# A change to a kernel

A Trainium2 kernel in raw Bass. Each change is traced through the code before it is run; then its result is given, and at the end why.

## The inputs

From the reference program:

~~~python
kernel_name = 'mk_seq_preln_d1_jaxref_r8_9f6566'
~~~

The reference program's inputs, by name, type and shape:

~~~text
L0_attn_x: float32 [16, 512, 128]
L0_attn_Wq: float32 [128, 128]
L0_attn_Wk: float32 [128, 128]
L0_attn_Wv: float32 [128, 128]
L0_attn_Wp: float32 [128, 128]
L0_attn_bp: float32 [128]
L0_attn_conv_w: float32 [128, 3]
L0_attn_conv_b: float32 [128]
L0_ffn_Wr: float32 [128, 64]
L0_ffn_br: float32 [64]
L0_ffn_Wup: float32 [64, 128, 32]
L0_ffn_bup: float32 [64, 32]
L0_ffn_Wgate: float32 [64, 128, 32]
L0_ffn_bgate: float32 [64, 32]
L0_ffn_Wdown: float32 [64, 32, 128]
L0_ffn_bdown: float32 [64, 128]
~~~

## The kernel

This version passes the check below. Parts that the changes do not touch are left out, as marked.

~~~python
from contextlib import ExitStack
import concourse.bass as bass
from concourse import mybir
F32 = mybir.dt.float32
F32R = mybir.dt.float32r
I32 = mybir.dt.int32
ALU = mybir.AluOpType
ACT = mybir.ActivationFunctionType
AX_X = mybir.AxisListType.X
P = 128
BATCH, SEQ = 16, 512
TOK = BATCH * SEQ
TT = SEQ // P
NT = TOK // P
HEADS, HD = 16, 8
E, H = 64, 32
CH = E * H // P
EPC = P // H
GROUP, KEEP = 64, 16
NG = TOK // GROUP
BUDGET = NG * KEEP
HALF = TOK // 2
HB = BATCH // 2
# ... lines 24 to 33 left out
RUN = 256
WG = 2 * RUN // GROUP
ROUND = float(1 << 23)
ABOVE = 1e6
C_ID, C_BLOCK, C_ONES, C_PAIR, C_IOTA, C_TRI, C_HEAD, C_SEL = 0, 128, 256, 384, 512, 640, 704, 720
# ... lines 39 to 41 left out
ONE = 1
# ... lines 43 to 81 left out
def attention_phase(nc, x, wqT, wkvT, wpT, bp, cst, par, xres, st):
    sems = []
    with ExitStack() as ctx:
        def sb(name, shape, dt=F32):
            return ctx.enter_context(nc.sbuf_tensor(name, shape, dt))
        def sb2(name, shape, dt=F32):
            return [sb(f"{name}{u}", shape, dt) for u in range(2)]
        def ps2(name, shape):
            return [ctx.enter_context(nc.psum_tensor(f"{name}{u}", shape, F32)) for u in range(2)]
        def sem(name):
            sems.append(ctx.enter_context(nc.semaphore(name)))
            return sems[-1]
# ... lines 94 to 124 left out
        psQ = ps2("psQ", [P, SEQ])
# ... lines 126 to 209 left out
        def _(pe):
            pe.wait_ge(w_in, ONE + 64)
            def turn_rows(i, u):
                pe.wait_ge(xn_ready[u], ONE + TT * i + TT)
                pe.wait_ge(y_ready[u], ONE + i)
                for j in range(TT):
                    mm = pe.transpose(psT[u][:, j * P:(j + 1) * P], xn[u][:, j, :], cst[:, C_ID:C_ID + P])
# ... lines 217 to 222 left out
            def key_value(i, u):
                pe.wait_ge(at_ready[u], ONE + i)
                for j in range(TT):
                    mm = pe.matmul(psKV[u][:, j, :], xnT[u][:, 1 + j * P:1 + (j + 1) * P], wkv_sb[:, :],
                                   start=True, stop=True)
                mm.then_inc(kv_ps[u], 1)
            def states(i, u):
                pe.wait_ge(k_ready[u], ONE + i + 1)
                pe.wait_ge(kv_act[u], ONE + 3 * i + 3)
                for j in range(TT):
                    mm = pe.matmul(psKV[u][:, 0, 0:P + 1], kk[u][:, j, :], v1[u][:, j, :],
                                   start=(j == 0), stop=(j == TT - 1))
                mm.then_inc(kvs_ps[u], 1)
            def attend(i, u):
                pe.wait_ge(kvs_ready[u], ONE + 2 * i + 2)
                pe.wait_ge(q_ready[u], ONE + i + 1)
                for j in range(TT):
                    mm = pe.matmul(psKV[u][:, j, 0:P + HEADS], qT[u][:, j * P:(j + 1) * P], kvs[u][:, :],
                                   start=True, stop=True)
                mm.then_inc(at_ps[u], 1)
            def turn_attention(i, u):
                pe.wait_ge(at_ready[u], ONE + i + 1)
                for j in range(TT):
                    mm = pe.transpose(psT[u][:, j * P:(j + 1) * P], att[u][:, j, :], cst[:, C_ID:C_ID + P])
                mm.then_inc(aT_ps[u], 1)
            def project(i, u):
                pe.wait_ge(y_ready[u], ONE + i + 1)
                for j in range(TT):
                    mm = pe.matmul(psQ[u][:, j * P:(j + 1) * P], yT[u][:, j * P:(j + 1) * P], wp_sb[:, :],
                                   start=False, stop=(j == TT - 1))
                mm.then_inc(o_ps[u], 1)
# ... lines 254 to 272 left out
        def _(dve):
# ... lines 274 to 282 left out
            def normalise(i, u):
# ... lines 284 to 291 left out
                for j in range(TT):
                    dve.tensor_scalar(xn[u][:, j, :], xres[:, bass.ds(t0 + j, 1), :], stat[u][:, 0, j:j + 1],
                                      stat[u][:, 1, j:j + 1], ALU.subtract, ALU.mult).then_inc(xn_ready[u], 1)
# ... lines 295 to 368 left out
def router_phase(nc, wr, br, cst, par, xres, st, xH, xL, score, xsave):
    sems = []
    with ExitStack() as ctx:
        def sb(name, shape, dt=F32):
            return ctx.enter_context(nc.sbuf_tensor(name, shape, dt))
        def sb2(name, shape, dt=F32):
            return [sb(f"{name}{u}", shape, dt) for u in range(2)]
        def ps2(name, shape):
            return [ctx.enter_context(nc.psum_tensor(f"{name}{u}", shape, F32)) for u in range(2)]
        def sem(name):
            sems.append(ctx.enter_context(nc.semaphore(name)))
            return sems[-1]
# ... lines 381 to 400 left out
        psS = ps2("r_psS", [P, TT // 2, P])
# ... lines 402 to 431 left out
        def _(act):
# ... lines 433 to 435 left out
            def slot(ahead, front, back):
# ... lines 437 to 449 left out
                if back:
# ... lines 451 to 453 left out
                    for r in range(2):
                        act.activation(dst[:, :, r, :], psS[u][r * E:(r + 1) * E, :, :],
# ... lines 456 to 458 left out
        def _(pool):
            with pool.Fori(0, HB) as i:
                for u in range(2):
                    pool.wait_ge(xH_ready[u], ONE + i + 1)
                    at = bass.ds((i + u * HB) * SEQ, SEQ)
                    pool.tensor_tensor(xL[:, at], xT[u][:, :], xH[:, at].bitcast(F32),
                                       ALU.subtract).then_inc(xL_ready[u], 1)
        @block.tensor
        def _(pe):
            pe.wait_ge(w_in, ONE + 32)
            def slot(ahead, front, back):
                if front:
# ... lines 471 to 473 left out
                    for j in range(TT):
                        mm = pe.matmul(psR[u][:, j, :], xT[u][:, j * P:(j + 1) * P], wr_sb[:, :],
                                       start=True, stop=True)
                    mm.then_inc(lg_ps[u], 1)
                if ahead:
# ... lines 479 to 481 left out
                    for j in range(TT):
                        mm = pe.transpose(psT[u][:, j * P:(j + 1) * P], xn[u][:, j, :], cst[:, C_ID:C_ID + P])
                    mm.then_inc(xT_ps[u], 1)
                if back:
# ... lines 486 to 488 left out
                    for j in range(0, TT, 2):
                        mm = pe.transpose(psS[u][:, j // 2, :], pr[u][:, j:j + 2, :].rearrange("p a e -> p (a e)"),
                                          cst[:, C_ID:C_ID + P])
                    mm.then_inc(pT_ps[u], 1)
            run_slots(pe, slot)
        @block.vector
        def _(dve):
# ... lines 496 to 500 left out
            def normalise(i, u):
# ... lines 502 to 509 left out
                for j in range(TT):
                    dve.tensor_scalar(xn[u][:, j, :], xres[:, bass.ds(t0 + j, 1), :], stat[u][:, 0, j:j + 1],
                                      stat[u][:, 1, j:j + 1], ALU.subtract, ALU.mult).then_inc(xn_ready[u], 1)
            def shift(i, u):
                dve.wait_ge(lg_ps[u], ONE + i + 1)
                dve.wait_ge(lc_done[u], ONE + i)
                dve.tensor_tensor(lg[u][:, :, :], psR[u][:, :, :],
                                  br_sb[:, :].unsqueeze(1).broadcast_to([P, TT, E]),
                                  ALU.add).then_inc(lg_done[u], 1)
                dve.wait_ge(lg_done[u], ONE + i + 1)
                dve.tensor_reduce(mx[u][:, :], lg[u][:, :, :], AX_X, ALU.max).then_inc(mx_done[u], 1)
                dve.wait_ge(mx_done[u], ONE + i + 1)
                dve.wait_ge(ex_done[u], ONE + i)
                dve.tensor_tensor(lc[u][:, :, :], lg[u][:, :, :],
                                  mx[u][:, :].unsqueeze(2).broadcast_to([P, TT, E]),
                                  ALU.subtract).then_inc(lc_done[u], 1)
            def scale(i, u):
                dve.wait_ge(ex_done[u], ONE + i + 1)
                dve.wait_ge(rs_done[u], ONE + i)
                dve.tensor_reduce(sm[u][:, :], ex[u][:, :, :], AX_X, ALU.add).then_inc(sm_done[u], 1)
# ... lines 530 to 534 left out
                dve.tensor_tensor(pr[u][:, :, :], ex[u][:, :, :],
                                  rs[u][:, :].unsqueeze(2).broadcast_to([P, TT, E]),
# ... lines 537 to 545 left out
def merge_steps(first, last):
    steps = []
    block = 2 * first
    while block <= last:
# ... lines 550 to 559 left out
def approach(dve, out, here, ago, count, count_ago, goal, tmp, sem, tally):
    num, den, move, cap = tmp
    dve.wait_ge(sem, ONE + tally.total)
    dve.tensor_tensor(den, count_ago, count, ALU.subtract).then_inc(sem, tally.one())
    if isinstance(goal, float):
        dve.tensor_scalar(num, count, goal, None, ALU.subtract).then_inc(sem, tally.one())
    else:
        dve.tensor_tensor(num, count, goal, ALU.subtract).then_inc(sem, tally.one())
    dve.tensor_tensor(move, here, ago, ALU.subtract).then_inc(sem, tally.one())
    dve.tensor_scalar(cap, here, 0.2, None, ALU.mult).then_inc(sem, tally.one())
    dve.wait_ge(sem, ONE + tally.total)
    dve.scalar_tensor_tensor(den, den, 0.0, den, ALU.is_equal, ALU.add).then_inc(sem, tally.one())
    dve.tensor_tensor(move, move, num, ALU.mult).then_inc(sem, tally.one())
    dve.wait_ge(sem, ONE + tally.total)
    dve.reciprocal(den, den).then_inc(sem, tally.one())
    dve.wait_ge(sem, ONE + tally.total)
    dve.tensor_tensor(move, move, den, ALU.mult).then_inc(sem, tally.one())
    dve.wait_ge(sem, ONE + tally.total)
    dve.tensor_tensor(move, move, cap, ALU.min).then_inc(sem, tally.one())
    dve.wait_ge(sem, ONE + tally.total)
    dve.scalar_tensor_tensor(move, cap, -1.0, move, ALU.mult, ALU.max).then_inc(sem, tally.one())
    dve.wait_ge(sem, ONE + tally.total)
    dve.tensor_tensor(out, here, move, ALU.add).then_inc(sem, tally.one())
class Tally:
    def __init__(self):
        self.total = 0
    def one(self):
        self.total += 1
        return 1
def sort_step(dve, src, dst, step, sem, tally):
# ... lines 590 to 599 left out
    dve.wait_ge(sem, ONE + tally.total)
    dve.tensor_tensor(o0, i0, i1, ALU.max).then_inc(sem, tally.one())
    dve.tensor_tensor(o1, i0, i1, ALU.min).then_inc(sem, tally.one())
def routing_phase(nc, wupT, wgateT, wdn, bdn, sel, cst, score, wU, wG, wD, selR, bdR, onesR, w_stage, bd_stage):
    sems = []
    with ExitStack() as ctx:
        def sb(name, shape, dt=F32):
            return ctx.enter_context(nc.sbuf_tensor(name, shape, dt))
        def sem(name):
            sems.append(ctx.enter_context(nc.semaphore(name)))
            return sems[-1]
        bufs = [sb("sort0", [P, HALF]), sb("sort1", [P, HALF])]
# ... lines 612 to 628 left out
        first = sb("first", [P, 1])
        inside = sb("inside", [P, 1])
        seen = sb("seen", [P, 1])
        pads = sb("pads", [P, 1])
        padrow = sb("padrow", [P, RUN])
        missed = sb("missed", [P, 6])
        miss_all = sb("miss_all", [1, 1], I32)
# ... lines 636 to 643 stand in the diff
        M = sb("M", [E, NG])
        cand = sb("cand", [E, 1], I32)
        dec = sb("dec", [E, 1], I32)
        cnt = sb("cnt", [E, 1])
        junk = sb("junk", [E, NG])
        gt = sb("gt", [E, NG])
        eqg = sb("eqg", [E, NG])
        left = sb("left", [E, 1])
        cum = sb("cum", [E, NG])
        pos = sb("pos", [E, NG])
        tot = sb("tot", [E, NG])
        take = sb("take", [E, NG])
        kept = sb("kept", [E, NG])
        big = sb("big", [E, NG])
        mins = sb("mins", [E, NG])
        lim = sb("lim", [E, 2])
        lim2 = sb("lim2", [P, 2])
        reach = sb("reach", [P, 2])
        excess = sb("excess", [1, 1], I32)
        same = sb("same", [P, 1])
        above = sb("above", [P, 1])
        other = sb("other", [P, 1])
        before = sb("before", [P, 1])
        room = sb("room", [P, 1])
        psC = ctx.enter_context(nc.psum_tensor("psC", [E, 1], F32))
        psA = ctx.enter_context(nc.psum_tensor("psA", [E, NG], F32))
        psB = ctx.enter_context(nc.psum_tensor("psB", [E, NG], F32))
# ... lines 671 to 676 stand in the diff
        level_counted = sem("level_counted")
        level_ps = sem("level_ps")
        limits_counted = sem("limits_counted")
        limits_ps = sem("limits_ps")
        groups_ready = sem("groups_ready")
        groups_ps = sem("groups_ps")
# ... lines 683 to 688 stand in the diff
        dec_ready = sem("dec_ready")
        tie_in = sem("tie_in")
        tie_ps = sem("tie_ps")
        chain = sem("chain")
        lim_ready = sem("lim_ready")
# ... lines 694 to 699 stand in the diff
        w_low = sem("w_low")
        bd_zero = sem("bd_zero")
        start_semaphores(nc, sems)
        block = ctx.enter_context(nc.Block())
        @block.sync
        def _(sp):
            sp.dma_start(w_stage[:, :], wupT).then_inc(w_in[0], 16)
# ... lines 707 to 715 left out
        def _(pool):
            pool.memset(bdR[E:P, 1, :].bitcast(F32), 0.0).then_inc(bd_zero, 1)
            pool.wait_ge(bd_zero, ONE + 1)
            for n, w in enumerate((wU, wG, wD)):
                pool.wait_ge(w_high, ONE + n + 1)
                pool.tensor_tensor(w[:, 1, :], w_stage[:, :], w[:, 0, :].bitcast(F32),
                                   ALU.subtract).then_inc(w_low, 1)
            pool.wait_ge(w_high, ONE + 4)
            pool.wait_ge(w_low, ONE + 3)
            pool.tensor_tensor(bdR[0:E, 1, :], bd_stage[0:E, :], bdR[0:E, 0, :].bitcast(F32),
                               ALU.subtract).then_inc(w_low, 1)
        @block.scalar
        def _(act):
            for n, w in enumerate((wU, wG, wD)):
                act.wait_ge(w_in[n], ONE + 16)
                act.activation(w[:, 0, :], w_stage[:, :], ACT.Copy).then_inc(w_high, 1)
            act.wait_ge(w_in[4], ONE + 32)
            act.activation(bdR[:, 0, :], bd_stage[:, :], ACT.Copy).then_inc(w_high, 1)
# ... lines 734 to 740 stand in the diff
        def _(pe):
            ones = cst[0:E, C_ONES:C_ONES + E]
            for n in range(LEVEL_ROUNDS):
                pe.wait_ge(level_counted, ONE + n + 1)
                pe.matmul(psS[:, n:n + 1], cst[:, C_ONES:C_ONES + P], lcnt[:, n:n + 1],
                          start=True, stop=True).then_inc(level_ps, 1)
            for n in range(1 + ROUNDS):
                pe.wait_ge(limits_counted, ONE + 2 * n + 2)
                pe.matmul(psK[:, :], cst[:, C_PAIR:C_PAIR + P], hcnt[n][:, :],
                          start=True, stop=True).then_inc(limits_ps, 1)
                if n == 0:
# ... lines 752 to 768 stand in the diff
        @block.vector
        def _(dve):
            S0, S1 = bufs
            done = Tally()
            for n, guess in enumerate(LEVELS):
                dve.memset(level[:, n:n + 1], guess).then_inc(window, done.one())
                dve.memset(inv_level[:, n:n + 1], 1.0 / guess).then_inc(window, done.one())
            tmp1 = [t[:, 0:1] for t in (num, den, move, cap)]
            for n in range(LEVEL_ROUNDS):
                dve.wait_ge(window, ONE + done.total)
                dve.tensor_scalar(bufs[n % 2][:, 0:SAMPLE], score[:, 0:SAMPLE], level[:, n:n + 1], 0.0,
                                  ALU.is_ge, ALU.add, accum_out=lcnt[:, n:n + 1]).then_inc(level_counted, 1)
                if n:
                    dve.wait_ge(level_ps, ONE + n + 1)
                    dve.tensor_copy(lall[:, n - 1:n + 1], psS[:, n - 1:n + 1]).then_inc(window, done.one())
                    approach(dve, inv_level[:, n + 1:n + 2], inv_level[:, n:n + 1], inv_level[:, n - 1:n],
                             lall[:, n:n + 1], lall[:, n - 1:n], float(BUDGET * GROUP * SAMPLE // HALF),
                             tmp1, window, done)
                    if n + 1 < LEVEL_ROUNDS:
                        dve.wait_ge(window, ONE + done.total)
                        dve.reciprocal(level[:, n + 1:n + 2], inv_level[:, n + 1:n + 2]).then_inc(window, done.one())
            dve.wait_ge(window, ONE + done.total)
# ... lines 791 to 796 left out
            dve.wait_ge(window, ONE + done.total)
            dve.reciprocal(limit[1][:, :], inv[1][:, :]).then_inc(window, done.one())
            for r in range(1 + ROUNDS):
                here, then = limit[r + 1], ranks[r]
                dve.wait_ge(window, ONE + done.total)
                for c in range(2):
                    dve.tensor_scalar(bufs[c][:, :], score[:, :], here[:, c:c + 1], 0.0, ALU.is_ge, ALU.add,
                                      accum_out=hcnt[r][:, c:c + 1]).then_inc(limits_counted, 1)
                dve.wait_ge(limits_ps, ONE + r + 1)
                dve.tensor_copy(ranks[r + 1][:, :], psK[:, :]).then_inc(window, done.one())
                if r == 0:
                    dve.tensor_copy(then[:, 0:1], psK[:, 1:2]).then_inc(window, done.one())
                    dve.tensor_copy(then[:, 1:2], psK[:, 0:1]).then_inc(window, done.one())
                    dve.tensor_scalar(whole[:, 0:2], psK[:, :], 1.0 / GROUP, -63.0 / 128, ALU.mult,
                                      ALU.add).then_inc(window, done.one())
                    dve.tensor_scalar(whole[:, 2:4], psK[:, :], 1.0 / GROUP, 63.0 / 128, ALU.mult,
                                      ALU.add).then_inc(window, done.one())
                    dve.wait_ge(window, ONE + done.total)
                    dve.tensor_scalar(whole[:, :], whole[:, :], ROUND, None, ALU.add).then_inc(window, done.one())
                    dve.wait_ge(window, ONE + done.total)
                    dve.tensor_scalar(whole[:, :], whole[:, :], -ROUND, None, ALU.add).then_inc(groups_ready, 1)
                    dve.wait_ge(groups_ready, ONE + 1)
                    dve.tensor_scalar(must[:, 0:1], whole[:, 0:1], float(GROUP), -1.0, ALU.mult,
                                      ALU.add).then_inc(window, done.one())
                    dve.tensor_scalar(must[:, 1:2], whole[:, 3:4], float(GROUP), None,
                                      ALU.mult).then_inc(window, done.one())
                    dve.tensor_scalar(goal[:, 0:1], whole[:, 0:1], float(GROUP), -SLACK, ALU.mult,
                                      ALU.add).then_inc(window, done.one())
                    dve.tensor_scalar(goal[:, 1:2], whole[:, 3:4], float(GROUP), SLACK, ALU.mult,
                                      ALU.add).then_inc(window, done.one())
                    dve.tensor_scalar(empty[:, :], whole[:, 0:1], 0.0, 2.0, ALU.is_equal,
                                      ALU.mult).then_inc(window, done.one())
                    dve.wait_ge(window, ONE + done.total)
                    dve.tensor_scalar(must[:, 0:1], must[:, 0:1], 0.0, None, ALU.max).then_inc(window, done.one())
                    dve.tensor_scalar(goal[:, 0:1], goal[:, 0:1], 0.0, None, ALU.max).then_inc(window, done.one())
                if r < ROUNDS:
                    approach(dve, inv[r + 2][:, :], inv[r + 1][:, :], inv[r][:, :], ranks[r + 1][:, :], then[:, :],
                             goal[:, :], [t[:, :] for t in (num, den, move, cap)], window, done)
                    dve.wait_ge(window, ONE + done.total)
                    dve.reciprocal(limit[r + 2][:, :], inv[r + 2][:, :]).then_inc(window, done.one())
                if r == ROUNDS - 1:
                    dve.wait_ge(window, ONE + done.total)
# ... lines 839 to 842 left out
            dve.scalar_tensor_tensor(S0[:, :], score[:, :], top, score[:, :], ALU.is_lt,
                                     ALU.mult).then_inc(window, done.one())
            dve.tensor_scalar(first[:, :], psK[:, 0:1], 1.0 / GROUP, -63.0 / 128, ALU.mult,
                              ALU.add).then_inc(window, done.one())
            dve.wait_ge(window, ONE + done.total)
            for c in range(HALF // CHUNK):
                dve.max(runs[0][:, 8 * c:8 * c + 8], S0[:, c * CHUNK:(c + 1) * CHUNK]).then_inc(gathered, 1)
            dve.tensor_scalar(first[:, :], first[:, :], ROUND, None, ALU.add).then_inc(window, done.one())
            dve.memset(padrow[:, :], 0.0).then_inc(window, done.one())
            dve.wait_ge(window, ONE + done.total)
            dve.tensor_scalar(first[:, :], first[:, :], -ROUND, None, ALU.add).then_inc(window, done.one())
            dve.wait_ge(window, ONE + done.total)
            dve.scalar_tensor_tensor(pads[:, :], first[:, :], -float(GROUP), reached[:, 0:1], ALU.mult,
                                     ALU.add).then_inc(window, done.one())
            dve.wait_ge(window, ONE + done.total)
            dve.tensor_scalar(padrow[0:E, 0:GROUP], cst[0:E, C_IOTA:C_IOTA + GROUP], pads[0:E, :], ABOVE, ALU.is_lt,
                              ALU.mult).then_inc(window, done.one())
            dve.wait_ge(groups_ps, ONE + 1)
            dve.tensor_scalar(missed[:, 0:1], psQ[:, 1:2], float(BUDGET), None, ALU.is_gt).then_inc(missed_ready, 1)
            dve.tensor_scalar(missed[:, 1:2], psQ[:, 0:1], float(BUDGET), None, ALU.is_lt).then_inc(missed_ready, 1)
            dve.tensor_tensor(missed[:, 2:3], reached[:, 0:1], must[:, 0:1], ALU.is_gt).then_inc(missed_ready, 1)
            dve.tensor_tensor(missed[:, 3:4], reached[:, 1:2], must[:, 1:2], ALU.is_lt).then_inc(missed_ready, 1)
            dve.tensor_tensor(inside[:, :], hcnt[ROUNDS][:, 1:2], hcnt[ROUNDS][:, 0:1],
                              ALU.subtract).then_inc(window, done.one())
            dve.wait_ge(gathered, ONE + HALF // CHUNK)
            a, b = runs
            width, run = FOUND, 8
            for longest in (32, 128):
# ... lines 871 to 875 left out
                dve.wait_ge(window, ONE + done.total)
# ... lines 877 to 885 left out
            dve.wait_ge(window, ONE + done.total)
            dve.tensor_scalar(b[:, RUN:2 * RUN], a[:, 0:RUN], bottom, 0.0, ALU.is_ge, ALU.add,
                              accum_out=seen[:, :]).then_inc(window, done.one())
# ... lines 889 to 893 left out
            dve.wait_ge(window, ONE + done.total)
            dve.tensor_tensor(missed[:, 4:5], seen[:, :], inside[:, :], ALU.is_lt).then_inc(missed_ready, 1)
            dve.tensor_tensor(missed[:, 5:6], a[:, RUN - 1:RUN], bottom, ALU.is_ge).then_inc(missed_ready, 1)
            dve.tensor_copy(pair[0][:, 0:RUN], a[0:E, 0:RUN]).then_inc(window, done.one())
            dve.tensor_copy(pair[0][:, RUN:2 * RUN], a[E:P, 0:RUN]).then_inc(window, done.one())
            a, b = pair
            for step in [(2 * RUN, 0)] + halving_steps(RUN, GROUP):
                sort_step(dve, a[:, :], b[:, :], step, window, done)
                a, b = b, a
            dve.wait_ge(window, ONE + done.total)
# ... lines 904 to 926 stand in the diff
                src, dst = score, S0
                for step in merge_steps(1, HALF):
                    sort_step(dve, src[:, :], dst[:, :], step, sorted_, full)
                    src, dst = dst, S1 if dst is S0 else S0
                dve.wait_ge(sorted_, ONE + full.total)
                dve.tensor_copy(dst[E:P, :], src[0:E, :]).then_inc(sorted_, full.one())
                dve.tensor_copy(dst[0:E, :], src[E:P, :]).then_inc(sorted_, full.one())
                dve.wait_ge(sorted_, ONE + full.total)
                dve.tensor_tensor(src[0:E, :], src[0:E, :], dst[0:E, ::-1], ALU.max).then_inc(sorted_, full.one())
                dve.tensor_tensor(src[E:P, :], src[E:P, :], dst[E:P, ::-1], ALU.min).then_inc(sorted_, full.one())
                for step in halving_steps(HALF, GROUP):
                    sort_step(dve, src[:, :], dst[:, :], step, sorted_, full)
                    src, dst = dst, src
                dve.wait_ge(sorted_, ONE + full.total)
                g = src[:, :].rearrange("p (g r) -> p g r", r=GROUP)
                dve.tensor_reduce(gsum[:, :], g, AX_X, ALU.add).then_inc(sorted_, full.one())
                dve.tensor_reduce(gmin[:, :], g, AX_X, ALU.min).then_inc(sorted_, full.one())
                dve.wait_ge(sorted_, ONE + full.total)
                for half in range(2):
                    dve.tensor_copy(G[:, half * NG // 2:(half + 1) * NG // 2],
                                    gsum[half * E:(half + 1) * E, :]).then_inc(sorted_, full.one())
# ... lines 948 to 1001 stand in the diff
                                  accum_out=same[:, :]).then_inc(tied, 1)
                dve.tensor_scalar(S1[:, :], score[:, :], thr, 0.0, ALU.is_gt, ALU.add,
                                  accum_out=above[:, :]).then_inc(tied, 1)
                dve.memset(before[0:E, :], 0.0).then_inc(tied, 1)
                dve.wait_ge(tied, ONE + 3)
                dve.tensor_copy(before[E:P, :], same[0:E, :]).then_inc(tied, 1)
                dve.tensor_copy(other[E:P, :], above[0:E, :]).then_inc(tied, 1)
                dve.tensor_copy(other[0:E, :], above[E:P, :]).then_inc(tied, 1)
                dve.tensor_tensor(room[:, :], lim2[:, 1:2], above[:, :], ALU.subtract).then_inc(tied, 1)
                dve.wait_ge(tied, ONE + 7)
                dve.tensor_tensor(room[:, :], room[:, :], other[:, :], ALU.subtract).then_inc(tied, 1)
                dve.tensor_tensor_scan(S1[:, :], S0[:, :], S0[:, :], before[:, :], ALU.add,
                                       ALU.bypass).then_inc(tied, 1)
                dve.wait_ge(tied, ONE + 9)
                dve.scalar_tensor_tensor(S1[:, :], S1[:, :], room[:, :], S0[:, :], ALU.is_gt,
# ... lines 1017 to 1022 left out
            dve.scalar_tensor_tensor(score[:, :], score[:, :], thr, score[:, :], ALU.is_ge, ALU.mult)
def experts_phase(nc, out, xsave, par, cst, score, xH, xL, wU, wG, wD, selR, bdR, onesR):
    sems = []
    with ExitStack() as ctx:
        def sb(name, shape, dt=F32, side="left"):
            return ctx.enter_context(nc.sbuf_tensor(name, shape, dt, side=side))
        def sb2(name, shape, dt=F32):
            return [sb(f"{name}{u}", shape, dt) for u in range(2)]
        def ps2(name, shape):
            return [ctx.enter_context(nc.psum_tensor(f"{name}{u}", shape, F32)) for u in range(2)]
        def sem(name):
            sems.append(ctx.enter_context(nc.semaphore(name)))
            return sems[-1]
# ... lines 1036 to 1051 left out
        psO = ctx.enter_context(nc.psum_tensor("psO", [P, SEQ], F32))
        psT = ctx.enter_context(nc.psum_tensor("psT_e", [P, SEQ], F32))
        fs_high = sem2("fs_high")
        fs_ready = sem2("fs_ready")
        raw_in = [ctx.enter_context(nc.semaphore(f"raw_in{u}")) for u in range(2)]
        xr_in = [ctx.enter_context(nc.semaphore(f"xr_in{u}")) for u in range(2)]
# ... lines 1058 to 1079 left out
        block = ctx.enter_context(nc.Block())
# ... lines 1081 to 1090 left out
        def _(pool):
            with pool.Fori(0, HB) as i:
                for h in range(2):
# ... lines 1094 to 1099 left out
                    pool.tensor_tensor(fs[h][:, :], raw[h][:, :], cst[:, C_ONES:C_ONES + 1].broadcast_to([P, SEQ]),
                                       ALU.mult).then_inc(fs_high[h], 1)
                    pool.wait_ge(fs_high[h], ONE + i + 1)
                    pool.tensor_tensor(fs[h][E:P, :], raw[h][E:P, :], fs[h][E:P, :].bitcast(F32),
                                       ALU.subtract).then_inc(fs_ready[h], 1)
# ... lines 1105 to 1111 left out
        def back(i, g, k, first=False):
            if g >= k:
                return i, g - k
            return None if first else (i - 1, 2 * CH + g - k)
        def batch_before(i, h, first):
            if h:
                return i, 0
            return None if first else (i - 1, 1)
        @block.scalar
        def _(act):
# ... lines 1122 to 1136 left out
            def step(i, g, first):
                h, c = g // CH, g % CH
                before = batch_before(i, h, first)
# ... lines 1140 to 1142 left out
                if back(i, g, 2, first):
# ... lines 1144 to 1149 left out
        def _(pe):
# ... lines 1151 to 1176 left out
            def score_sums(i, h):
                pe.wait_ge(y_ready[1 - h], ONE + TT * (i + h))
                for j in range(TT):
                    mm = pe.matmul(psT[:, 2 * j:2 * j + 2], fs[h][:, j * P:(j + 1) * P], onesR[:, :],
                                   start=True, stop=True)
                mm.then_inc(den_ps[h], 1)
            def turn(i, h):
                pe.wait_ge(oT_ready[h], ONE + i + 1)
                pe.wait_ge(den_done[h], ONE + i + 1)
                for j in range(TT):
                    mm = pe.transpose(psT[:, j * P:(j + 1) * P], oT[h][:, j * P:(j + 1) * P], cst[:, C_ID:C_ID + P])
                mm.then_inc(oTT_ps[h], 1)
# ... lines 1189 to 1205 left out
        def _(dve):
# ... lines 1207 to 1221 left out
            def low_part(i, g):
# ... lines 1223 to 1225 left out
                dve.tensor_tensor(hidL[q][:, :], hid[p][:, :], hidH[q][:, :].bitcast(F32),
                                  ALU.subtract).then_inc(hidL_ready[q], 1)
# ... lines 1228 to 1260 left out
def build(nc, a, out):
    with ExitStack() as ctx:
        def sb(name, shape, dt=F32):
            return ctx.enter_context(nc.sbuf_tensor(name, shape, dt))
        cst = sb("cst", [P, C_SEL])
# ... lines 1266 to 1269 left out
        tables_in = ctx.enter_context(nc.semaphore("tables_in"))
        eps_set = ctx.enter_context(nc.semaphore("eps_set"))
        with nc.Block() as block:
            @block.sync
            def _(sp):
                sp.dma_start(cst[:, :], a["cst"][:, 0:C_SEL]).then_inc(tables_in, 16)
# ... lines 1276 to 1281 left out
        with nc.sbuf_tensor("xres", [P, NT, P], F32, side="right") as xres:
# ... lines 1283 to 1292 left out
        with (nc.sbuf_tensor("w_stage", [P, E * H], F32) as w_stage,
              nc.sbuf_tensor("bd_stage", [P, P], F32) as bd_stage):
# ... lines 1295 to 1342 left out
~~~

## The check

Each version is built for the chip and then run in the instruction-level simulator with its race detector on. The run must end, and the outputs must be finite and agree with the reference within bounds. A version can fail by a data race, a semaphore race, a deadlock, NaN or inf, wrong values, a read of memory that it has not written, or a refusal by the build. The simulator fills memory that was never written with NaN and refuses most reads of bytes that still belong to an earlier tile. The race detector takes semaphore waits and drains, with what follows from them, as order. Queue order serves between TensorE's matmuls and transposes, except in the row-tile case below; on another engine it does not order a compute instruction's write after an earlier compute instruction's read, whatever the distance. It also counts as data races, when nothing orders them, two engines on one PSUM bank and 32-partition quadrant, reads included; two matmuls from different row tiles of one tiling mode into one bank and quadrant; and two Pool instructions in which different Q7 cores both read or both write the same 16 partitions, the cores being counted from each operand's start partition. A wait on an engine's compute instruction covers its earlier compute instructions. Most reads of SBUF or PSUM bytes last written under another tensor's name are refused, padding included.

## Change 1, to the kernel above

~~~diff
--- before.py
+++ after.py
@@ -636,8 +636,18 @@
         pair = [sb("pair0", [E, 2 * RUN]), sb("pair1", [E, 2 * RUN])]
         wsum = sb("wsum", [E, WG])
         wmin = sb("wmin", [E, WG])
-        rel = sb("rel", [E, NG])
-        at = [sb(f"at{n}", [E, NG]) for n in range(2)]
+        spread_out = bufs[1][0:E, 0:E * WG].rearrange("p (e g) -> p e g", g=WG)
+        beats = [bufs[0][:, n * E * WG:(n + 1) * E * WG] for n in range(2)]
+        own = sb("own", [P, WG // 2])
+        higher = sb("higher", [P, WG // 2])
+        need = sb("need", [P, 1])
+        least = sb("least", [P, 1])
+        least_at = sb("least_at", [P, P])
+        lam = sb("lam", [P, 1])
+        wkept = sb("wkept", [E, WG])
+        wout = sb("wout", [E, WG])
+        nkept = sb("nkept", [E, 1])
+        wrong = sb("wrong", [1, 1])
         gsum = sb("gsum", [P, NG // 2])
         gmin = sb("gmin", [P, NG // 2])
         G = sb("G", [E, NG])
@@ -671,6 +681,7 @@
         psS = ctx.enter_context(nc.psum_tensor("psS", [P, LEVEL_ROUNDS], F32))
         psK = ctx.enter_context(nc.psum_tensor("psK", [P, 2], F32))
         psQ = ctx.enter_context(nc.psum_tensor("psQ", [P, 2], F32))
+        psW = ctx.enter_context(nc.psum_tensor("psW", [P, E * WG], F32))
         psX = ctx.enter_context(nc.psum_tensor("psX", [1, 1], F32))
         sorted_ = sem("sorted_")
         window = sem("window")
@@ -683,6 +694,14 @@
         missed_ready = sem("missed_ready")
         missed_ps = sem("missed_ps")
         gathered = sem("gathered")
+        spread_ready = sem("spread_ready")
+        spread_ps = sem("spread_ps")
+        least_ready = sem("least_ready")
+        least_ps = sem("least_ps")
+        nkept_ready = sem("nkept_ready")
+        nkept_ps = sem("nkept_ps")
+        flag_ready = sem("flag_ready")
+        full_lim = sem("full_lim")
         cand_ready = sem("cand_ready")
         cnt_ready = sem("cnt_ready")
         cnt_ps = sem("cnt_ps")
@@ -694,6 +713,7 @@
         lim_moved = sem("lim_moved")
         reach_ready = sem("reach_ready")
         reach_ps = sem("reach_ps")
+        excess_ready = sem("excess_ready")
         tied = sem("tied")
         w_in = [sem(f"w_in_{n}") for n in ("u", "g", "d", "s", "b")]
         w_high = sem("w_high")
@@ -734,7 +754,7 @@
             act.wait_ge(w_in[3], ONE + 16)
             act.activation(selR[:, :], w_stage[:, :], ACT.Copy).then_inc(w_high, 1)
             act.activation(onesR[:, :], cst[:, C_ONES:C_ONES + 2], ACT.Copy).then_inc(w_high, 1)
-            act.wait_ge(lim_ready, ONE + 2)
+            act.wait_ge(lim_ready, ONE + 1)
             act.activation(lim2[0:E, :], lim[:, :], ACT.Copy).then_inc(lim_moved, 1)
             act.activation(lim2[E:P, :], lim[:, :], ACT.Copy).then_inc(lim_moved, 1)
         @block.tensor
@@ -752,17 +772,27 @@
                     pe.wait_ge(groups_ready, ONE + 1)
                     pe.matmul(psQ[:, :], cst[0:E, C_ONES:C_ONES + P], whole[0:E, 1:3],
                               start=True, stop=True).then_inc(groups_ps, 1)
+            pe.wait_ge(spread_ready, ONE + 1)
+            pe.matmul(psW[:, :], cst[0:E, C_ONES:C_ONES + P], bufs[1][0:E, 0:E * WG],
+                      start=True, stop=True)
+            pe.matmul(psQ[:, 0:1], cst[0:E, C_ONES:C_ONES + P], first[0:E, :], start=True, stop=True).then_inc(spread_ps, 1)
             for n in range(6):
                 pe.wait_ge(missed_ready, ONE + n + 1)
-                mm = pe.matmul(psS[0:1, 0:1], cst[:, C_ONES:C_ONES + 1], missed[:, n:n + 1], start=n == 0, stop=n == 5)
-            mm.then_inc(missed_ps, 1)
-            for b in range(31):
-                pe.wait_ge(cnt_ready, ONE + b + 1)
-                pe.matmul(psC[:, :], ones, cnt[:, :], start=True, stop=True).then_inc(cnt_ps, 1)
-            pe.wait_ge(tie_in, ONE + 2)
-            pe.matmul(psC[:, :], ones, cnt[:, :], start=True, stop=True).then_inc(tie_ps, 1)
-            pe.matmul(psA[:, :], ones, eqg[:, :], start=True, stop=True).then_inc(tie_ps, 1)
-            pe.matmul(psB[:, :], cst[0:E, C_TRI:C_TRI + E], eqg[:, :], start=True, stop=True).then_inc(tie_ps, 1)
+                pe.matmul(psS[0:1, 0:1], cst[:, C_ONES:C_ONES + 1], missed[:, n:n + 1], start=n == 0, stop=n == 5)
+            pe.wait_ge(least_ready, ONE + 1)
+            pe.matmul(psW[:, 0:P], cst[:, C_ONES:C_ONES + P], least_at[:, :], start=True, stop=True).then_inc(least_ps, 1)
+            pe.wait_ge(nkept_ready, ONE + 1)
+            pe.matmul(psQ[0:1, 1:2], cst[0:E, C_ONES:C_ONES + 1], nkept[:, :], start=True, stop=True).then_inc(nkept_ps, 1)
+            pe.wait_ge(flag_ready, ONE + 1)
+            useless = pe.value_load(miss_all[:, :], min_val=0, max_val=P * HALF)
+            with pe.If(useless != 0):
+                for b in range(31):
+                    pe.wait_ge(cnt_ready, ONE + b + 1)
+                    pe.matmul(psC[:, :], ones, cnt[:, :], start=True, stop=True).then_inc(cnt_ps, 1)
+                pe.wait_ge(tie_in, ONE + 2)
+                pe.matmul(psC[:, :], ones, cnt[:, :], start=True, stop=True).then_inc(tie_ps, 1)
+                pe.matmul(psA[:, :], ones, eqg[:, :], start=True, stop=True).then_inc(tie_ps, 1)
+                pe.matmul(psB[:, :], cst[0:E, C_TRI:C_TRI + E], eqg[:, :], start=True, stop=True).then_inc(tie_ps, 1)
             pe.wait_ge(reach_ready, ONE + 2)
             pe.matmul(psX[:, :], cst[:, C_ONES:C_ONES + 1], reach[:, 0:1], start=True, stop=False)
             pe.matmul(psX[:, :], cst[:, C_ONES:C_ONES + 1], reach[:, 1:2], start=False, stop=True).then_inc(reach_ps, 1)
@@ -904,23 +934,49 @@
             g = a[:, :].rearrange("p (g r) -> p g r", r=GROUP)
             dve.tensor_reduce(wsum[:, :], g, AX_X, ALU.add).then_inc(window, done.one())
             dve.tensor_reduce(wmin[:, :], g, AX_X, ALU.min).then_inc(window, done.one())
-            dve.tensor_scalar(rel[:, :], cst[0:E, C_IOTA:C_IOTA + NG], first[0:E, :], None,
-                              ALU.subtract).then_inc(window, done.one())
-            dve.wait_ge(window, ONE + done.total)
-            dve.tensor_scalar(G[:, :], rel[:, :], 0.0, ABOVE, ALU.is_lt, ALU.mult).then_inc(window, done.one())
-            dve.tensor_scalar(M[:, :], rel[:, :], 0.0, ABOVE, ALU.is_lt, ALU.mult).then_inc(window, done.one())
-            for j in range(WG):
-                dve.wait_ge(window, ONE + done.total)
-                dve.tensor_scalar(at[0][:, :], rel[:, :], float(j), wsum[:, j:j + 1], ALU.is_equal,
-                                  ALU.mult).then_inc(window, done.one())
-                dve.tensor_scalar(at[1][:, :], rel[:, :], float(j), wmin[:, j:j + 1], ALU.is_equal,
-                                  ALU.mult).then_inc(window, done.one())
-                dve.wait_ge(window, ONE + done.total)
-                dve.tensor_tensor(G[:, :], G[:, :], at[0][:, :], ALU.add).then_inc(window, done.one())
-                dve.tensor_tensor(M[:, :], M[:, :], at[1][:, :], ALU.add).then_inc(window, done.one())
-            dve.wait_ge(missed_ps, ONE + 1)
-            dve.tensor_copy(miss_all[:, :], psS[0:1, 0:1]).then_inc(window, done.one())
-            dve.wait_ge(window, ONE + done.total)
+            dve.wait_ge(window, ONE + done.total)
+            dve.tensor_tensor(spread_out, wsum[:, :].unsqueeze(1).broadcast_to([E, E, WG]),
+                              cst[0:E, C_ID:C_ID + E].unsqueeze(2).broadcast_to([E, E, WG]),
+                              ALU.mult).then_inc(spread_ready, 1)
+            dve.tensor_copy(own[0:E, :], wsum[:, 0:WG // 2]).then_inc(window, done.one())
+            dve.tensor_copy(own[E:P, :], wsum[:, WG // 2:WG]).then_inc(window, done.one())
+            dve.wait_ge(window, ONE + done.total)
+            dve.wait_ge(spread_ps, ONE + 1)
+            dve.tensor_scalar(need[:, :], psQ[:, 0:1], -1.0, float(BUDGET), ALU.mult,
+                              ALU.add).then_inc(window, done.one())
+            for j in range(WG // 2):
+                dve.tensor_scalar(beats[j % 2], psW[:, :], own[:, j:j + 1], 0.0, ALU.is_gt, ALU.add,
+                                  accum_out=higher[:, j:j + 1]).then_inc(window, done.one())
+            dve.wait_ge(window, ONE + done.total)
+            dve.tensor_scalar(higher[:, :], higher[:, :], need[:, :], 100.0 * ABOVE, ALU.is_ge,
+                              ALU.mult).then_inc(window, done.one())
+            dve.wait_ge(window, ONE + done.total)
+            dve.tensor_tensor(higher[:, :], higher[:, :], own[:, :], ALU.add).then_inc(window, done.one())
+            dve.wait_ge(window, ONE + done.total)
+            dve.tensor_reduce(least[:, :], higher[:, :], AX_X, ALU.min).then_inc(window, done.one())
+            dve.wait_ge(window, ONE + done.total)
+            dve.tensor_scalar(least_at[:, :], cst[:, C_ID:C_ID + P], least[:, :], None,
+                              ALU.mult).then_inc(least_ready, 1)
+            dve.wait_ge(least_ps, ONE + 1)
+            dve.tensor_reduce(lam[:, :], psW[:, 0:P], AX_X, ALU.min).then_inc(window, done.one())
+            dve.wait_ge(window, ONE + done.total)
+            dve.tensor_scalar(wkept[:, :], wsum[:, :], lam[0:E, :], 0.0, ALU.is_ge, ALU.add,
+                              accum_out=nkept[:, :]).then_inc(window, done.one())
+            dve.tensor_scalar(wout[:, :], wsum[:, :], lam[0:E, :], 4.0, ALU.is_lt, ALU.mult).then_inc(window, done.one())
+            dve.wait_ge(window, ONE + done.total)
+            dve.tensor_tensor(nkept[:, :], nkept[:, :], first[0:E, :], ALU.add).then_inc(nkept_ready, 1)
+            dve.tensor_tensor(wout[:, :], wout[:, :], wmin[:, :], ALU.add).then_inc(window, done.one())
+            dve.wait_ge(window, ONE + done.total)
+            dve.wait_ge(nkept_ready, ONE + 1)
+            dve.tensor_reduce(lim[:, 0:1], wout[:, :], AX_X, ALU.min).then_inc(window, done.one())
+            dve.tensor_scalar(lim[:, 1:2], nkept[:, :], float(GROUP), None, ALU.mult).then_inc(window, done.one())
+            dve.wait_ge(nkept_ps, ONE + 1)
+            dve.tensor_scalar(wrong[:, :], psQ[0:1, 1:2], float(BUDGET), -1.0, ALU.is_equal,
+                              ALU.mult).then_inc(window, done.one())
+            dve.wait_ge(window, ONE + done.total)
+            dve.scalar_tensor_tensor(miss_all[:, :], wrong[:, :], 1.0, psS[0:1, 0:1], ALU.add,
+                                     ALU.add).then_inc(flag_ready, 1)
+            dve.wait_ge(flag_ready, ONE + 1)
             useless = dve.value_load(miss_all[:, :], min_val=0, max_val=P * HALF)
             with dve.If(useless != 0):
                 full = Tally()
@@ -948,54 +1004,56 @@
                     dve.tensor_copy(M[:, half * NG // 2:(half + 1) * NG // 2],
                                     gmin[half * E:(half + 1) * E, :]).then_inc(sorted_, full.one())
                 dve.wait_ge(sorted_, ONE + full.total)
-            dve.memset(cand[:, :], 1 << 30).then_inc(cand_ready, 1)
-            for n, b in enumerate(range(30, -1, -1)):
-                dve.wait_ge(cand_ready, ONE + n + 1)
-                if n:
-                    dve.wait_ge(cnt_ps, ONE + n)
-                dve.tensor_scalar(junk[:, :], G[:, :], cand[:, :].bitcast(F32), 0.0, ALU.is_ge, ALU.add,
-                                  accum_out=cnt[:, :]).then_inc(cnt_ready, 1)
-                dve.wait_ge(cnt_ps, ONE + n + 1)
-                dve.tensor_scalar(dec[:, :], psC[:, :], float(BUDGET), float(1 << b), ALU.is_lt,
-                                  ALU.mult).then_inc(dec_ready, 1)
-                dve.wait_ge(dec_ready, ONE + n + 1)
-                dve.scalar_tensor_tensor(cand[:, :], dec[:, :], (1 << b) >> 1, cand[:, :], ALU.bitwise_or,
-                                         ALU.bitwise_xor).then_inc(cand_ready, 1)
-            dve.wait_ge(cand_ready, ONE + 32)
-            lam = cand[:, :].bitcast(F32)
-            dve.tensor_scalar(gt[:, :], G[:, :], lam, 0.0, ALU.is_gt, ALU.add,
-                              accum_out=cnt[:, :]).then_inc(tie_in, 1)
-            dve.tensor_scalar(eqg[:, :], G[:, :], lam, None, ALU.is_equal).then_inc(tie_in, 1)
-            dve.wait_ge(tie_ps, ONE + 3)
-            dve.tensor_scalar(left[:, :], psC[:, :], -1.0, float(BUDGET), ALU.mult, ALU.add).then_inc(chain, 1)
-            dve.tensor_copy(tot[:, :], psA[:, :]).then_inc(chain, 1)
-            dve.wait_ge(chain, ONE + 2)
-            dve.tensor_tensor_scan(cum[:, :], tot[:, :], tot[:, :], 0.0, ALU.add, ALU.bypass).then_inc(chain, 1)
-            dve.wait_ge(chain, ONE + 3)
-            dve.tensor_tensor(pos[:, :], cum[:, :], tot[:, :], ALU.subtract).then_inc(chain, 1)
-            dve.wait_ge(chain, ONE + 4)
-            dve.tensor_tensor(cum[:, :], psB[:, :], pos[:, :], ALU.add).then_inc(chain, 1)
-            dve.wait_ge(chain, ONE + 5)
-            dve.scalar_tensor_tensor(take[:, :], cum[:, :], left[:, :], eqg[:, :], ALU.is_lt,
-                                     ALU.mult).then_inc(chain, 1)
-            dve.wait_ge(chain, ONE + 6)
-            dve.tensor_tensor(kept[:, :], take[:, :], gt[:, :], ALU.add).then_inc(chain, 1)
-            dve.wait_ge(chain, ONE + 7)
-            dve.tensor_scalar(big[:, :], kept[:, :], -4.0, 4.0, ALU.mult, ALU.add).then_inc(chain, 1)
-            dve.tensor_reduce(cnt[:, :], kept[:, :], AX_X, ALU.add).then_inc(chain, 1)
-            dve.wait_ge(chain, ONE + 9)
-            dve.tensor_tensor(mins[:, :], big[:, :], M[:, :], ALU.add).then_inc(chain, 1)
-            dve.tensor_scalar(lim[:, 1:2], cnt[:, :], float(GROUP), None, ALU.mult).then_inc(lim_ready, 1)
-            dve.wait_ge(chain, ONE + 10)
-            dve.tensor_reduce(lim[:, 0:1], mins[:, :], AX_X, ALU.min).then_inc(lim_ready, 1)
+                dve.memset(cand[:, :], 1 << 30).then_inc(cand_ready, 1)
+                for n, b in enumerate(range(30, -1, -1)):
+                    dve.wait_ge(cand_ready, ONE + n + 1)
+                    if n:
+                        dve.wait_ge(cnt_ps, ONE + n)
+                    dve.tensor_scalar(junk[:, :], G[:, :], cand[:, :].bitcast(F32), 0.0, ALU.is_ge, ALU.add,
+                                      accum_out=cnt[:, :]).then_inc(cnt_ready, 1)
+                    dve.wait_ge(cnt_ps, ONE + n + 1)
+                    dve.tensor_scalar(dec[:, :], psC[:, :], float(BUDGET), float(1 << b), ALU.is_lt,
+                                      ALU.mult).then_inc(dec_ready, 1)
+                    dve.wait_ge(dec_ready, ONE + n + 1)
+                    dve.scalar_tensor_tensor(cand[:, :], dec[:, :], (1 << b) >> 1, cand[:, :], ALU.bitwise_or,
+                                             ALU.bitwise_xor).then_inc(cand_ready, 1)
+                dve.wait_ge(cand_ready, ONE + 32)
+                last = cand[:, :].bitcast(F32)
+                dve.tensor_scalar(gt[:, :], G[:, :], last, 0.0, ALU.is_gt, ALU.add,
+                                  accum_out=cnt[:, :]).then_inc(tie_in, 1)
+                dve.tensor_scalar(eqg[:, :], G[:, :], last, None, ALU.is_equal).then_inc(tie_in, 1)
+                dve.wait_ge(tie_ps, ONE + 3)
+                dve.tensor_scalar(left[:, :], psC[:, :], -1.0, float(BUDGET), ALU.mult, ALU.add).then_inc(chain, 1)
+                dve.tensor_copy(tot[:, :], psA[:, :]).then_inc(chain, 1)
+                dve.wait_ge(chain, ONE + 2)
+                dve.tensor_tensor_scan(cum[:, :], tot[:, :], tot[:, :], 0.0, ALU.add, ALU.bypass).then_inc(chain, 1)
+                dve.wait_ge(chain, ONE + 3)
+                dve.tensor_tensor(pos[:, :], cum[:, :], tot[:, :], ALU.subtract).then_inc(chain, 1)
+                dve.wait_ge(chain, ONE + 4)
+                dve.tensor_tensor(cum[:, :], psB[:, :], pos[:, :], ALU.add).then_inc(chain, 1)
+                dve.wait_ge(chain, ONE + 5)
+                dve.scalar_tensor_tensor(take[:, :], cum[:, :], left[:, :], eqg[:, :], ALU.is_lt,
+                                         ALU.mult).then_inc(chain, 1)
+                dve.wait_ge(chain, ONE + 6)
+                dve.tensor_tensor(kept[:, :], take[:, :], gt[:, :], ALU.add).then_inc(chain, 1)
+                dve.wait_ge(chain, ONE + 7)
+                dve.tensor_scalar(big[:, :], kept[:, :], -4.0, 4.0, ALU.mult, ALU.add).then_inc(chain, 1)
+                dve.tensor_reduce(cnt[:, :], kept[:, :], AX_X, ALU.add).then_inc(chain, 1)
+                dve.wait_ge(chain, ONE + 9)
+                dve.tensor_tensor(mins[:, :], big[:, :], M[:, :], ALU.add).then_inc(chain, 1)
+                dve.tensor_scalar(lim[:, 1:2], cnt[:, :], float(GROUP), None, ALU.mult).then_inc(full_lim, 1)
+                dve.wait_ge(chain, ONE + 10)
+                dve.tensor_reduce(lim[:, 0:1], mins[:, :], AX_X, ALU.min).then_inc(full_lim, 1)
+                dve.wait_ge(full_lim, ONE + 2)
+            dve.sem_inc(lim_ready, 1)
             dve.wait_ge(lim_moved, ONE + 2)
             thr = lim2[:, 0:1]
             dve.tensor_scalar(S0[:, :], score[:, :], thr, 0.0, ALU.is_ge, ALU.add,
                               accum_out=reach[:, 0:1]).then_inc(reach_ready, 1)
             dve.tensor_scalar(reach[:, 1:2], lim2[:, 1:2], -0.5, None, ALU.mult).then_inc(reach_ready, 1)
             dve.wait_ge(reach_ps, ONE + 1)
-            dve.tensor_copy(excess[:, :], psX[:, :]).then_inc(chain, 1)
-            dve.wait_ge(chain, ONE + 11)
+            dve.tensor_copy(excess[:, :], psX[:, :]).then_inc(excess_ready, 1)
+            dve.wait_ge(excess_ready, ONE + 1)
             surplus = dve.value_load(excess[:, :], min_val=0, max_val=2 * E * HALF)
             with dve.If(surplus != 0):
                 dve.tensor_scalar(S0[:, :], score[:, :], thr, 0.0, ALU.is_equal, ALU.add,
~~~

### Trace

1. Hunks in order.
- SBUF: `rel` and `at` go. `spread_out` (a view of `bufs[1]`), `beats` (views of `bufs[0]`), `own`, `higher`, `need`, `least`, `least_at`, `lam`, `wkept`, `wout`, `nkept`, `wrong` come.
- PSUM: `psW` [128, 512].
- Eight semaphores, then `excess_ready`.
- ScalarE waits for `lim_ready` at ONE+1 instead of ONE+2.
- TensorE: four new matmuls into `psW` and `psQ`, a value load, and an `If` round the old 31 rounds.
- VectorE: direct selection in place of the `G`/`M` scatter.
- VectorE: the binary search moves into its `If`; `dve.sem_inc(lim_ready, 1)` and `excess_ready` are new.

2. Space. E·WG = 64·8 = 512, so each view is 512 columns; `beats` ends at 1024 of HALF = 4096. Removed: 3·128·4 = 1536 bytes per partition. Added: under 700. SBUF shrinks. `psW` is 2048 bytes, one bank exactly. The PSUM tensors are psC, psA, psB, psS, psK, psQ, psW, psX: eight.

3. Could small PSUM tensors be packed, so that `psW` straddles two banks? In the passing code TensorE writes `psS[0:1, 0:1]` after `missed_ready` ONE+1 while VectorE may still read `psQ` for `missed[:, 1:2]`. Packed tightly, psS and psQ would lie in one bank and that would be a conflict. The passing version therefore keeps them apart, which fits one bank per tensor: eight of eight. The Trainium skill gives eight 2 KiB banks per partition.

4. Spread. `spread_out[e, e', g] = wsum[e, g]·I[e, e']`, shapes [64, 64, 8], after a window wait on `wsum`. TensorE waits for `spread_ready` and contracts with 64 rows of ones, so each `psW` row holds all 512 sums, each one value plus zeros. The second matmul puts the sum of `first` in `psQ[:, 0:1]`; `first` finished before earlier window waits. VectorE's old reads of `psQ` precede the spread instruction and are covered. Closed.

5. `need` reads `psQ[:, 0:1]` after `spread_ps`, whose increment sits on the second matmul; the skill says matmuls complete in program order, so `psW` is covered too. Meanwhile TensorE writes psS, another bank.

6. The `beats` loop, four trips: j = 0 writes columns 0..511, j = 1 512..1023, j = 2 the first again, j = 3 the second again. Is j = 2 after j = 0 an unordered write? No instruction reads `beats`, so the stated write-after-read case does not arise. Adjacent writes use different halves, so j = 1 intervenes between the two writers of one half. The stated rules leave write after write at that distance less explicit; it stays the riskiest new access. Earlier users of S0, such as `dve.max`, are covered by the `gathered` wait. `higher[:, j]` columns are disjoint and are followed by a window wait.

7. Selection. BUDGET = 128·16 = 2048; need = 2048 − Σfirst. A group with `need` or more strictly larger sums gets 1e8 added; the others keep their own sum. Can padded sums pass 1e8? At most 64·1e6 = 6.4e7, so no. The minimum over four columns goes through `least_at`, diagonal times `least`; ones times the diagonal gives every row all 128 minima, and `lam` is the smallest kept sum. Partition 70 holds expert 6, columns 4..7, matching the two `own` copies.

8. `psW[:, 0:P]` is rewritten after `least_ready`. All four reads of `psW` are covered by the window wait before `higher` is scaled. `lam` reads after `least_ps`. No bank overlap between the engines.

9. `nkept` is the in-window count from `accum_out`, then plus `first`, with a window wait between. TensorE waits for `nkept_ready` and writes `psQ[0:1, 1:2]`; the read for `need` is long finished. `wrong` reads after `nkept_ps`. With total 2048 it is −1, so `miss_all = −1 + 1 + psS`; with a tie it is 0, so `miss_all` is at least 1 and the full path runs. Both values lie within the bounds of the value load. The `psS` read needs the six `missed` matmuls: they precede the `nkept` matmul in the queue, so `nkept_ps` covers them. One PSUM input only.

10. Limits. `wout` is `wmin`, plus 4 where the sum is below `lam`. Did the old minimum differ? It gave 1e6 to earlier groups and 4 or more to rejected ones, so a kept window minimum still decides, and with none kept the result is at least 4 either way. `lim[:, 1:2]` is count times 64, as before.

11. Does `dve.sem_inc(lim_ready, 1)` run before `lim` lands? The skill warns that a sequencer-only increment does not wait for engine completion. On the fast path both `lim` writes increment `window`, and the wait after `wrong` covers them before the increment. In the `If`, `full_lim` ONE+2 is awaited first. ScalarE's ONE+1 is then reached once on either path.

12. Do the branches agree? TensorE and VectorE both load `miss_all` after `flag_ready`; nothing later rewrites it in the printed lines. Either both run 31 rounds, `cnt_ready` up to ONE+31, or neither does. `chain` ends at ten inside the branch; the old wait for eleven is replaced by `excess_ready` ONE+1, so the skipped path leaves no waiter. `missed_ps` has lost its increment and its printed wait together.

13. Legality. A value load on TensorE is new here; SBUF is readable by all engines, and the guarding `flag_ready` wait precedes it. Two-input VectorE instructions start both inputs at partition 0, so no quadrant mismatch appears. Matmul widths are 512, 1, 128 and 1. All new tensors are written before they are read: `least_at` fully, `higher` by four columns, `own` by two halves.

14. Later reuse of `bufs[1]` by the full sort or the tie branch comes after `spread_ps`, so the TensorE read is over. Cycle check: VectorE waits in order spread, least, nkept, and TensorE serves in that order, its missed waits already satisfied.

15. No printed line yields a fault. The riskiest access is the second write of each `beats` half, closed by the absence of any reader and the intervening instruction; next is the queue-side `lim_ready` increment, closed by the window and `full_lim` waits. The forecast is a pass, with some doubt left on write-after-write treatment and on the TensorE value load.

Verdict before the run: it passes the check (chance of passing: 82 in 100).

### Result

The version failed with a data race.

~~~text
RaceCondition: Single-core race (core 0)
WRITE(sort0) without proper synchronization with prior op WRITE(sort0) which is DVE instruction #966, but this WRITE is only synchronized with DVE instructions through #964.
Prior Instruction I-2251 : DVE TensorScalarPtr out=[dt.float32@sort0_set:[[4096, 128], [1, 512]], dt.float32@higher_set:[[4, 128], [1, 1]]] in=[dt.float32@psW_set:[[512, 128], [1, 512]], dt.float32@own_set:[[4, 128], [1, 1]], 0] op0=AluOpType.is_gt reverse0=False op1=AluOpType.add reverse1=False apply_transpose=False is_tensor_scalar_addr=False is_scalar_tensor_tensor=False is_tensor_tensor_scan=False negate_second_output=False  update:S[window]++1
Current Instruction I-2253 : DVE TensorScalarPtr out=[dt.float32@sort0_set:[[4096, 128], [1, 512]], dt.float32@higher_set+2:[[4, 128], [1, 1]]] in=[dt.float32@psW_set:[[512, 128], [1, 512]], dt.float32@own_set+2:[[4, 128], [1, 1]], 0] op0=AluOpType.is_gt reverse0=False op1=AluOpType.add reverse1=False apply_transpose=False is_tensor_scalar_addr=False is_scalar_tensor_tensor=False is_tensor_tensor_scan=False negate_second_output=False  update:S[window]++1
~~~

## Trying a fix

The message reports a write after a write on `sort0`, the name of `bufs[0]`. The prior instruction I-2251, DVE #966, writes columns 0 to 511 and `higher` column 0, so it is trip j = 0. I-2253 has `higher_set+2`, so it is trip j = 2, and `beats[j % 2]` gives it the same columns. No wait stands inside the loop; DVE is known complete only through #964, which fits the two `own` copies before `need`. Step 6 raised this pair but closed it wrongly: neither the absent reader nor trip j = 1 orders the writes. Trips j = 1 and j = 3 have the same slip at 512 to 1023. The added `beats` views and their index set it off. A repair needs order or separate bytes. Four views use 4 * 512 = 2048 of 4096 free columns and cure both pairs without new waits.

~~~diff
--- before.py
+++ after.py
@@ -638,5 +638,5 @@
         wmin = sb("wmin", [E, WG])
         spread_out = bufs[1][0:E, 0:E * WG].rearrange("p (e g) -> p e g", g=WG)
-        beats = [bufs[0][:, n * E * WG:(n + 1) * E * WG] for n in range(2)]
+        beats = [bufs[0][:, n * E * WG:(n + 1) * E * WG] for n in range(WG // 2)]
         own = sb("own", [P, WG // 2])
         higher = sb("higher", [P, WG // 2])
@@ -946,5 +946,5 @@
                               ALU.add).then_inc(window, done.one())
             for j in range(WG // 2):
-                dve.tensor_scalar(beats[j % 2], psW[:, :], own[:, j:j + 1], 0.0, ALU.is_gt, ALU.add,
+                dve.tensor_scalar(beats[j], psW[:, :], own[:, j:j + 1], 0.0, ALU.is_gt, ALU.add,
                                   accum_out=higher[:, j:j + 1]).then_inc(window, done.one())
             dve.wait_ge(window, ONE + done.total)
~~~

The four trips now write disjoint quarters of the first 2048 columns of `bufs[0]`, and disjoint columns of `higher`, so no pair inside the loop shares bytes. The `gathered` wait covers earlier reads of S0, and the `window` wait after the loop covers these writes before S0 is reused. No count and no allocation changes. What remains is a second fault hidden by the first, perhaps in the branches or at the queue-side `lim_ready` increment; a pass is expected. Chance of passing: 86 in 100.

The patched version passed the check.

The run confirms that four separate views remove the reported overlap, and that no second fault hid behind it in this check; the patched version was not run on a chip. It does not test trips 1 and 3 apart from trips 0 and 2. The patch cures the fault by giving each write its own bytes. It adds no wait and gives up no part of the change, only 1024 more columns of `bufs[0]` used as scratch.

## Why change 1 failed

Two VectorE writes of the same bytes need a wait that covers the first, or a drain, between them, even with another instruction in between. The rule comes from the check, which takes semaphore waits and drains, with what follows from them, as order; the message applies it to write after write. Before the change, the `G`/`M` loop reused `at[0]` and `at[1]` in every trip, but `dve.wait_ge(window, ONE + done.total)` stood at the top of each.

On a chip no harm is likely: `beats` is never read, only `accum_out` counts are used, and the next write to `S0` follows later window waits. The Trainium skill's VectorE page also describes a drain between instructions; it measures stale reads after writes, not swapped writes. Not run.

The trace in hindsight. Step 6 went wrong. It traced the trips correctly, "j = 2 the first again", but left write after write as "less explicit" instead of counting it as a fault. The check's sentence that queue order off TensorE does not order a write after an earlier read does not name write after write, but neither does it grant an exemption. The passing code pointed the other way: it alternates `bufs[n % 2]` in the level rounds with a window wait at the top of every trip. The new loop alternates in the same way without that wait. Step 15 named this access as the riskiest, yet called it closed on the same two grounds; that closure is false.

To carry over. When VectorE writes the same bytes twice, as in a loop that recycles discard buffers for `accum_out` instructions, look between the two writes for a wait that covers the first, or for a drain. Without either, the second write is a race for this checker, even if nobody reads the bytes and another instruction lies between.
